# A change to a kernel

A Trainium2 kernel in Tile for eight cores. Each change is traced through the code before it is run; then its result is given, and at the end why.

## The inputs

From the reference program:

~~~python
kernel_name = 'mk_seq_postln_d1_jaxref_r4_e854fa'
~~~

The reference program's inputs, by name, type and shape, before any split over the cores:

~~~text
L0_attn_hidden_states: bfloat16 [2, 2048, 256]
L0_attn_Wq: bfloat16 [256, 256]
L0_attn_bq: bfloat16 [256]
L0_attn_Wk: bfloat16 [256, 256]
L0_attn_bk: bfloat16 [256]
L0_attn_Wv: bfloat16 [256, 256]
L0_attn_bv: bfloat16 [256]
L0_ffn_W_r: bfloat16 [256, 256]
L0_ffn_W_k: bfloat16 [256, 256]
L0_ffn_W_v: bfloat16 [256, 256]
L0_ffn_mu_r: bfloat16 [256]
L0_ffn_mu_k: bfloat16 [256]
~~~

## The kernel

This version passes the check below. Lines that stand in the diff are not repeated here, as marked.

~~~python
# ... lines 1 to 3 stand in the diff
import concourse.tile as tile
from concourse import mybir
BF = mybir.dt.bfloat16
F32 = mybir.dt.float32
ACT = mybir.ActivationFunctionType
ALU = mybir.AluOpType
# ... lines 10 to 16 stand in the diff
    inv = np.power(np.float32(10000.0), np.float32(-2.0) * np.arange(8, dtype=np.float32) / np.float32(16.0))
    ang = np.arange(S, dtype=np.float32)[:, None] * inv[None, :].astype(np.float32)
    cos, sin = np.repeat(np.cos(ang), 2, axis=1).T, np.repeat(np.sin(ang), 2, axis=1).T
    sgn = np.where(np.arange(16) % 2 == 0, -1.0, 1.0)[:, None]
    slot = np.concatenate([cos, sin * sgn], axis=0)
# ... lines 22 to 207 stand in the diff
            for ch in range(2):
                for dh in range(2):
                    nc.tensor.transpose(
                        ps[:, ch, dh * 128 : dh * 128 + 128], wf[n][:, dh, ch * 128 : ch * 128 + 128], ident
                    )
            t = cp.tile([128, 2, 256], BF, name=n + "T")
            nc.vector.tensor_copy(out=t[:], in_=ps[:])
            if i is None:
                wT[n] = t
                return
            cur = cp.tile([128, 2, 256], BF, name=n + "cur")
            prv = cp.tile([128, 2, 256], BF, name=n + "prv")
            muf = cp.tile([128, 2], F32, name=n + "mu")
            muc = cp.tile([128, 2], F32, name=n + "muc")
# ... lines 222 to 402 stand in the diff
~~~

## The check

Each version is built for the chip and then run in the instruction-level simulator with its race detector on. The run must end, and the outputs must be finite and agree with the reference within bounds. A version can fail by a data race, a semaphore race, a deadlock, NaN or inf, wrong values, a read of memory that it has not written, or a refusal by the build. The simulator fills memory that was never written with NaN and refuses most reads of bytes that still belong to an earlier tile. Tile gives a tile its slot at its first write; tiles of one tag take their slots in the order in which the code first writes them, while other ready work may be reordered; a deadlock over slots is found when the kernel is built.

## Change 1, to the kernel above

~~~diff
--- before.py
+++ after.py
@@ -1,3 +1,4 @@
+import contextlib
 import numpy as np
 import ml_dtypes
 import concourse.bass as bass
@@ -10,7 +11,7 @@
 GROUPS = [list(range(8))]
 S = 2048
 D = 256
-EXT = 514
+NA = 386
 def input_shard_spec():
     return {"L0_attn_hidden_states": ("core_a", None, None)}
 def _rope():
@@ -22,186 +23,193 @@
     return np.tile(slot, (4, 1)).astype(np.float32)
 def _tables():
     tab = _rope()
-    t, p = np.meshgrid(np.arange(16), np.arange(128), indexing="ij")
-    tabk = tab[:, (16 * p + t).reshape(-1)]
-    tabq = np.zeros((4, 128, EXT), np.float32)
+    tabe = np.zeros((4, 128, 2), np.float32)
     mask = np.ones((4, 2, 1), np.float32)
     for c in range(4):
-        rows = np.concatenate([np.arange(512), [127, -1]]) + 512 * c
-        tabq[c] = tab[:, rows % S]
+        tabe[c] = tab[:, np.array([512 * c + 127, (512 * c - 1) % S])]
     mask[0, 1, 0] = 0.0
     m = np.arange(128)
     ident = np.eye(128, dtype=np.float32)
     dup = ((m[:, None] // 32 == m[None, :] // 32) & (m[:, None] % 16 == m[None, :] % 16)).astype(np.float32)
-    return tabk, tabq, mask, np.concatenate([ident, dup], axis=1)
+    return tab, tabe, mask, np.concatenate([ident, dup], axis=1)
 def kernel(tc, ins, outs):
     nc = tc.nc
     x = ins["L0_attn_hidden_states"]
     out = outs[0]
     bf = ml_dtypes.bfloat16
-    tabk_np, tabq_np, mask_np, const_np = _tables()
-    tabk_d = nc.inline_tensor(tabk_np.astype(bf), name="tabk")
-    tabq_d = nc.inline_tensor(tabq_np.astype(bf), name="tabq")
+    tab_np, tabe_np, mask_np, const_np = _tables()
+    tab_d = nc.inline_tensor(tab_np.astype(bf), name="ropetab")
+    tabe_d = nc.inline_tensor(tabe_np.astype(bf), name="ropeext")
     mask_d = nc.inline_tensor(mask_np, name="maskx")
     const_d = nc.inline_tensor(const_np.astype(bf), name="constm")
-    import contextlib
+    PE, AC, DV = mybir.EngineType.PE, mybir.EngineType.Activation, mybir.EngineType.DVE
     with contextlib.ExitStack() as st:
         cp = st.enter_context(tc.sbuf_pool(name="cp", bufs=1))
-        pp = st.enter_context(tc.sbuf_pool(name="pp", bufs=4))
+        pp = st.enter_context(tc.sbuf_pool(name="pp", bufs=5))
         wk = st.enter_context(tc.sbuf_pool(name="wk", bufs=2))
         ps_sc = st.enter_context(tc.psum_pool(name="ps_sc", bufs=2))
         ps_av = st.enter_context(tc.psum_pool(name="ps_av", bufs=1))
         ps_mi = st.enter_context(tc.psum_pool(name="ps_mi", bufs=1))
-        nc.scalar.preload_act_table_set("natural_log_exp_and_others")
         pid = nc.sync.partition_id()
-        c4 = pid % 4
-        x_sb = cp.tile([128, 16, D], BF, name="x_sb")
-        xr = x[0].rearrange("(p t) d -> p t d", t=16)
+        xs = [cp.tile([128, 4, D], BF, name=f"xs{s}") for s in range(4)]
+        tab = [cp.tile([128, 512], BF, name=f"tab{s}") for s in range(4)]
         wq = cp.tile([128, 2, D], BF, name="wq")
         wkk = cp.tile([128, 2, D], BF, name="wkk")
         wv = cp.tile([128, 2, D], BF, name="wv")
         const = cp.tile([128, 256], BF, name="const")
         brow = cp.tile([1, 2, 256], BF, name="brow")
-        tabk = cp.tile([128, S], BF, name="tabk")
-        tabq = cp.tile([128, EXT], BF, name="tabq")
+        tabe = cp.tile([128, 2], BF, name="tabe")
         maskx = cp.tile([2, 1], F32, name="maskx")
-        xq = cp.tile([128, 4, D], BF, name="xq")
         xe = cp.tile([2, D], BF, name="xe")
         bvb = cp.tile([128, D], BF, name="bvb")
         mu = cp.tile([128, 2, 2], BF, name="mu")
         wf = {n: cp.tile([128, 2, D], BF, name=n) for n in ("W_r", "W_k", "W_v")}
+        offs = [nc.sync.snap(((pid + s) % 4) * 512) for s in range(4)]
+        def load_slab(s):
+            nc.sync.dma_start(
+                out=xs[s][:], in_=x[0][bass.ds(offs[s], 512), :].rearrange("(t p) d -> p t d", p=128)
+            )
+        def load_tab(s):
+            nc.sync.dma_start(out=tab[s][:], in_=tab_d[:, bass.ds(offs[s], 512)])
         nc.scalar.dma_start(out=const[:], in_=const_d[:, :])
-        nc.sync.dma_start(out=x_sb[:, 0:4, :], in_=xr[:, 0:4, :])
+        nc.scalar.dma_start(out=wq[:], in_=ins["L0_attn_Wq"].rearrange("(h p) d -> p h d", p=128))
         nc.scalar.dma_start(out=wkk[:], in_=ins["L0_attn_Wk"].rearrange("(h p) d -> p h d", p=128))
-        nc.scalar.dma_start(out=wq[:], in_=ins["L0_attn_Wq"].rearrange("(h p) d -> p h d", p=128))
-        nc.gpsimd.dma_start(out=brow[:, 0, :], in_=ins["L0_attn_bq"][None, :])
-        nc.gpsimd.dma_start(out=brow[:, 1, :], in_=ins["L0_attn_bk"][None, :])
-        nc.sync.dma_start(
-            out=xq[:], in_=x[0][bass.ds(c4 * 512, 512), :].rearrange("(t p) d -> p t d", p=128)
-        )
-        nc.sync.dma_start(out=tabq[:], in_=tabq_d[bass.ds(c4, 1), :, :].rearrange("o p f -> (o p) f"))
-        nc.scalar.dma_start(out=tabk[:, 0:512], in_=tabk_d[:, 0:512])
-        nc.sync.dma_start(out=x_sb[:, 4:8, :], in_=xr[:, 4:8, :])
-        nc.scalar.dma_start(out=tabk[:, 512:], in_=tabk_d[:, 512:])
+        nc.scalar.dma_start(out=brow[:, 0, :], in_=ins["L0_attn_bq"][None, :])
+        nc.scalar.dma_start(out=brow[:, 1, :], in_=ins["L0_attn_bk"][None, :])
+        nc.scalar.preload_act_table_set("natural_log_exp_and_others")
+        load_slab(0)
+        c4 = nc.sync.snap(pid % 4)
+        nc.sync.dma_start(out=xe[0:1, :], in_=x[0][bass.ds(offs[0] + 127, 1), :])
+        nc.sync.dma_start(out=xe[1:2, :], in_=x[0][bass.ds(offs[3] + 511, 1), :])
+        load_tab(0)
+        nc.sync.dma_start(out=tabe[:], in_=tabe_d[bass.ds(c4, 1), :, :].rearrange("o p f -> (o p) f"))
         nc.scalar.dma_start(out=wv[:], in_=ins["L0_attn_Wv"].rearrange("(h p) d -> p h d", p=128))
-        nc.sync.dma_start(out=xe[0:1, :], in_=x[0][bass.ds(c4 * 512 + 127, 1), :])
-        nc.sync.dma_start(out=xe[1:2, :], in_=x[0][bass.ds(((pid + 3) % 4) * 512 + 511, 1), :])
+        for s in range(1, 4):
+            load_slab(s)
+            load_tab(s)
         nc.sync.dma_start(out=maskx[:], in_=mask_d[bass.ds(c4, 1), :, :].rearrange("o p f -> (o p) f"))
-        nc.sync.dma_start(out=x_sb[:, 8:16, :], in_=xr[:, 8:16, :])
-        nc.gpsimd.dma_start(out=bvb[:], in_=ins["L0_attn_bv"][None, :].to_broadcast([128, D]))
-        for i, n in enumerate(("mu_r", "mu_k")):
-            nc.gpsimd.dma_start(out=mu[:, i, :], in_=ins["L0_ffn_" + n].rearrange("(h p) -> p h", p=128))
-        for n in ("W_r", "W_k", "W_v"):
-            nc.gpsimd.dma_start(out=wf[n][:], in_=ins["L0_ffn_" + n].rearrange("(h p) d -> p h d", p=128))
         ident = const[:, 0:128]
         dup = const[:, 128:256]
         one = cp.tile([1, 1], BF, name="one")
-        nc.vector.memset(one[:], 1.0)
         eps = cp.tile([128, 1], F32, name="eps")
-        nc.vector.memset(eps[:], 1e-5)
         vaug = cp.tile([128, 16, 16, 32], BF, name="vaug")
-        nc.gpsimd.memset(vaug[:], 1.0)
+        wst = {n: cp.tile([128, 2, 4, 128], BF, name="wst" + n) for n in "kq"}
+        bst = cp.tile([1, 2, 4, 128], BF, name="bst")
+        bcol = cp.tile([128, 8], F32, name="bcol")
+        xT = [cp.tile([128, 2, 512], BF, name=f"xT{s}") for s in range(4)]
+        xeT = cp.tile([128, 2, 2], BF, name="xeT")
+        KT = [[cp.tile([128, 512], BF, name=f"KT{g}{s}") for s in range(4)] for g in range(4)]
+        QTA = [cp.tile([128, NA], BF, name=f"QTA{g}") for g in range(4)]
+        QTB = cp.tile([128, 4, 128], BF, name="QTB")
+        xbv = cp.tile([128, 4, D], F32, name="xbv")
+        xbve = cp.tile([2, D], F32, name="xbve")
+        mv1 = cp.tile([128, 4, 2], F32, name="mv1")
+        rs1 = cp.tile([128, 4], F32, name="rs1")
+        mv2 = cp.tile([128, 3, 2], F32, name="mv2")
+        rs2 = cp.tile([128, 3], F32, name="rs2")
         def stack(src, dst, eng):
             eng.tensor_copy(out=dst[:, :, 0:16], in_=src)
             s2 = src.rearrange("p a (i two) -> p a i two", two=2)
             d2 = dst[:, :, 16:32].rearrange("p a (i two) -> p a i two", two=2)
             eng.tensor_copy(out=d2[:, :, :, 0], in_=s2[:, :, :, 1])
             eng.tensor_copy(out=d2[:, :, :, 1], in_=s2[:, :, :, 0])
-        wst = {}
-        for n, w, eng in (("k", wkk, nc.vector), ("q", wq, nc.gpsimd)):
-            t = cp.tile([128, 2, 4, 128], BF, name="wst" + n)
+        def stack_w(n, w, eng):
             stack(
                 w[:].rearrange("p h (a e) -> p (h a) e", e=16),
-                t[:].rearrange("p h g (a e) -> p (h g a) e", e=32),
+                wst[n][:].rearrange("p h g (a e) -> p (h g a) e", e=32),
                 eng,
             )
-            wst[n] = t
-        bst = cp.tile([1, 2, 4, 128], BF, name="bst")
-        stack(
-            brow[:].rearrange("p h (a e) -> p (h a) e", e=16),
-            bst[:].rearrange("p h g (a e) -> p (h g a) e", e=32),
-            nc.vector,
-        )
-        bps = ps_mi.tile([128, 8], F32, tag="mi", name="bps")
-        for i in range(2):
+        stack_w("k", wkk, nc.gpsimd)
+        nc.gpsimd.memset(vaug[:, 0:4, :, 16:32], 1.0)
+        nc.gpsimd.memset(vaug[:, 4:16, :, 16:32], 1.0)
+        nc.gpsimd.memset(mv1[:], 1.0)
+        nc.gpsimd.dma_start(out=bvb[:], in_=ins["L0_attn_bv"][None, :].to_broadcast([128, D]))
+        for i, n in enumerate(("mu_r", "mu_k")):
+            nc.gpsimd.dma_start(out=mu[:, i, :], in_=ins["L0_ffn_" + n].rearrange("(h p) -> p h", p=128))
+        for n in ("W_r", "W_k", "W_v"):
+            nc.gpsimd.dma_start(out=wf[n][:], in_=ins["L0_ffn_" + n].rearrange("(h p) d -> p h d", p=128))
+        for t in (1, 2, 3, 0):
+            nc.gpsimd.tensor_add(out=xbv[:, t, :], in0=xs[0][:, t, :], in1=bvb[:])
+        nc.gpsimd.tensor_add(out=xbve[:], in0=xe[:], in1=bvb[0:2, :])
+        def transpose_slab(s):
+            ps = ps_mi.tile([128, 2, 512], BF, tag="mi", name="tps")
+            for t in range(4):
+                for h in range(2):
+                    nc.tensor.transpose(
+                        ps[:, h, 128 * t : 128 * t + 128], xs[s][:, t, h * 128 : (h + 1) * 128], ident
+                    )
+            nc.vector.tensor_copy(out=xT[s][:], in_=ps[:])
+        def proj_k(g, s, pool=None, tag="mi"):
+            ps = (pool or ps_mi).tile([128, 512], F32, tag=tag, name="kps")
+            for h in range(2):
+                nc.tensor.matmul(ps[:], lhsT=wst["k"][:, h, g, :], rhs=xT[s][:, h, :], start=h == 0, stop=h == 1)
+            nc.vector.scalar_tensor_tensor(
+                out=KT[g][s][:], in0=ps[:], scalar=bcol[:, 4 + g : 5 + g], in1=tab[s][:], op0=ALU.add, op1=ALU.mult
+            )
+        qtmp = {}
+        def proj_qa1(g, pool=None, tag="mi"):
+            ps = (pool or ps_mi).tile([128, NA], F32, tag=tag, name="qps")
+            for rhs, lo, n in ((xT[0], 0, 384), (xeT, 384, 2)):
+                for h in range(2):
+                    r = rhs[:, h, 128:512] if n == 384 else rhs[:, h, :]
+                    nc.tensor.matmul(
+                        ps[:, lo : lo + n], lhsT=wst["q"][:, h, g, :], rhs=r, start=h == 0, stop=h == 1
+                    )
+            t = wk.tile([128, NA], BF, tag="qtmp", name="qtmp")
+            qtmp[g] = t
+            for lo, n, tb in ((0, 384, tab[0][:, 128:512]), (384, 2, tabe[:])):
+                nc.vector.scalar_tensor_tensor(
+                    out=t[:, lo : lo + n],
+                    in0=ps[:, lo : lo + n],
+                    scalar=bcol[:, g : g + 1],
+                    in1=tb,
+                    op0=ALU.add,
+                    op1=ALU.mult,
+                )
+        def proj_qa2(g, pool=None, tag="mi", eng=None):
+            ps = (pool or ps_mi).tile([128, NA], F32, tag=tag, name="qps2")
+            nc.tensor.matmul(ps[:], lhsT=dup, rhs=qtmp[g][:], start=True, stop=True)
+            if eng is nc.scalar:
+                nc.scalar.copy(out=QTA[g][:], in_=ps[:])
+            else:
+                nc.vector.tensor_copy(out=QTA[g][:], in_=ps[:])
+        def proj_qb1():
+            ps = ps_mi.tile([128, 4, 128], F32, tag="mi", name="qbps")
             for g in range(4):
-                nc.tensor.matmul(
-                    bps[:, 4 * i + g : 4 * i + g + 1], lhsT=bst[:, i, g, :], rhs=one[:], start=True, stop=True
-                )
-        bcol = cp.tile([128, 8], F32, name="bcol")
-        nc.vector.tensor_copy(out=bcol[:], in_=bps[:])
-        def transpose_rows(dst, srcs, eng):
-            n = sum(s.shape[0] for s in srcs)
-            pt = ps_sc.tile([128, 2, n], BF, tag="sc", name="tps")
-            for h in range(2):
-                o = 0
-                for s in srcs:
-                    r = s.shape[0]
-                    nc.tensor.transpose(pt[:, h, o : o + r], s[:, h * 128 : (h + 1) * 128], ident[:r, :r])
-                    o += r
-            if eng is nc.scalar:
-                eng.copy(out=dst, in_=pt[:])
-            else:
-                eng.tensor_copy(out=dst, in_=pt[:])
-        xT = cp.tile([128, 2, S], BF, name="xT")
-        xqT = cp.tile([128, 2, EXT], BF, name="xqT")
-        transpose_rows(xT[:, :, 0:512], [x_sb[:, t, :] for t in range(4)], nc.vector)
-        transpose_rows(xqT[:, :, 0:512], [xq[:, t, :] for t in range(4)], nc.scalar)
-        transpose_rows(xqT[:, :, 512:514], [xe[:]], nc.vector)
-        for q in range(1, 4):
-            transpose_rows(
-                xT[:, :, 512 * q : 512 * q + 512],
-                [x_sb[:, t, :] for t in range(4 * q, 4 * q + 4)],
-                nc.scalar if q == 2 else nc.vector,
-            )
-        KT = [cp.tile([128, S], BF, name=f"KT{g}") for g in range(4)]
-        QT = [cp.tile([128, EXT], BF, name=f"QT{g}") for g in range(4)]
-        def proj_k(g, ch, pool, tag):
-            ps = pool.tile([128, 512], F32, tag=tag, name="kps")
-            for h in range(2):
-                nc.tensor.matmul(
-                    ps[:], lhsT=wst["k"][:, h, g, :], rhs=xT[:, h, ch * 512 : ch * 512 + 512], start=h == 0, stop=h == 1
-                )
-            nc.vector.scalar_tensor_tensor(
-                out=KT[g][:, ch * 512 : ch * 512 + 512],
-                in0=ps[:],
-                scalar=bcol[:, 4 + g : 5 + g],
-                in1=tabk[:, ch * 512 : ch * 512 + 512],
-                op0=ALU.add,
-                op1=ALU.mult,
-            )
-        def proj_q(g, lo, n, pool, tag):
-            ps = pool.tile([128, n], F32, tag=tag, name="qps")
-            for h in range(2):
-                nc.tensor.matmul(
-                    ps[:], lhsT=wst["q"][:, h, g, :], rhs=xqT[:, h, lo : lo + n], start=h == 0, stop=h == 1
-                )
-            tmp = wk.tile([128, n], BF, tag="qtmp", name="qtmp")
-            nc.vector.scalar_tensor_tensor(
-                out=tmp[:], in0=ps[:], scalar=bcol[:, g : g + 1], in1=tabq[:, lo : lo + n], op0=ALU.add, op1=ALU.mult
-            )
-            ps2 = pool.tile([128, n], F32, tag=tag, name="qps2")
-            nc.tensor.matmul(ps2[:], lhsT=dup, rhs=tmp[:], start=True, stop=True)
-            nc.vector.tensor_copy(out=QT[g][:, lo : lo + n], in_=ps2[:])
-        def proj_v(t2, pool, tag):
-            ps = pool.tile([128, 2, 256], F32, tag=tag, name="vps")
-            for i in range(2):
-                t = 2 * t2 + i
                 for h in range(2):
                     nc.tensor.matmul(
-                        ps[:, i, :], lhsT=xT[:, h, t * 128 : t * 128 + 128], rhs=wv[:, h, :], start=h == 0, stop=h == 1
+                        ps[:, g, :], lhsT=wst["q"][:, h, g, :], rhs=xT[0][:, h, 0:128], start=h == 0, stop=h == 1
+                    )
+            t = wk.tile([128, 4, 128], BF, tag="qbtmp", name="qbtmp", bufs=1)
+            qtmp["B"] = t
+            for g in range(4):
+                nc.vector.scalar_tensor_tensor(
+                    out=t[:, g, :],
+                    in0=ps[:, g, :],
+                    scalar=bcol[:, g : g + 1],
+                    in1=tab[0][:, 0:128],
+                    op0=ALU.add,
+                    op1=ALU.mult,
+                )
+        def proj_qb2():
+            ps = ps_mi.tile([128, 512], F32, tag="mi", name="qbps2")
+            nc.tensor.matmul(ps[:], lhsT=dup, rhs=qtmp["B"][:].rearrange("p g n -> p (g n)"), start=True, stop=True)
+            nc.vector.tensor_copy(out=QTB[:].rearrange("p g n -> p (g n)"), in_=ps[:])
+        def proj_v(t2):
+            ps = ps_mi.tile([128, 2, 256], F32, tag="mi", name="vps")
+            for i in range(2):
+                s, t = divmod(2 * t2 + i, 4)
+                for h in range(2):
+                    nc.tensor.matmul(
+                        ps[:, i, :],
+                        lhsT=xT[s][:, h, t * 128 : t * 128 + 128],
+                        rhs=wv[:, h, :],
+                        start=h == 0,
+                        stop=h == 1,
                     )
             nc.vector.tensor_copy(
                 out=vaug[:, 2 * t2 : 2 * t2 + 2, :, 0:16], in_=ps[:].rearrange("p i (a e) -> p i a e", e=16)
             )
-        proj_q(0, 128, 386, ps_sc, "sc")
-        proj_k(0, 0, ps_sc, "sc")
-        for ch in range(1, 4):
-            proj_k(0, ch, ps_mi, "mi")
-            proj_v(2 * ch - 2, ps_mi, "mi")
-            proj_v(2 * ch - 1, ps_mi, "mi")
-        proj_v(6, ps_mi, "mi")
-        proj_v(7, ps_mi, "mi")
         wT = {}
         def ffn_weights(n, i):
             ps = ps_mi.tile([128, 2, 256], BF, tag="mi", name="wps")
@@ -222,181 +230,301 @@
             nc.gpsimd.tensor_copy(out=muf[:], in_=mu[:, i, :])
             nc.gpsimd.tensor_scalar(out=muc[:], in0=mu[:, i, :], scalar1=-1.0, scalar2=1.0, op0=ALU.mult, op1=ALU.add)
             for ch in range(2):
-                nc.gpsimd.tensor_scalar(
-                    out=cur[:, ch, :], in0=t[:, ch, :], scalar1=muf[:, ch : ch + 1], scalar2=None, op0=ALU.mult
-                )
-                nc.gpsimd.tensor_scalar(
-                    out=prv[:, ch, :], in0=t[:, ch, :], scalar1=muc[:, ch : ch + 1], scalar2=None, op0=ALU.mult
-                )
+                for o, m in ((cur, muf), (prv, muc)):
+                    nc.gpsimd.tensor_scalar(
+                        out=o[:, ch, :], in0=t[:, ch, :], scalar1=m[:, ch : ch + 1], scalar2=None, op0=ALU.mult
+                    )
             wT[n] = (cur, prv)
         ctxT = {}
-        def attention(blk, lo, n, feed):
-            per_bank = 512 // n
-            banks = []
-            for g in range(4):
-                for k0 in range(0, 16, per_bank):
-                    for h in range(4):
-                        banks.append([(g, k, h) for k in range(k0, min(16, k0 + per_bank))])
-            av = {}
-            fed = 0
-            ngrp = (len(banks) + 2) // 3
-            for i in range(0, len(banks), 3):
-                grp = banks[i : i + 3]
-                nb = len(grp)
-                w = len(grp[0]) * n
-                sc = ps_sc.tile([128, 3, 512], F32, tag="sc", name="sc")
-                for b, units in enumerate(grp):
-                    for u, (g, k, h) in enumerate(units):
-                        nc.tensor.matmul(
-                            sc[:, b, u * n : u * n + n],
-                            lhsT=KT[g][32 * h : 32 * h + 32, k * 128 : k * 128 + 128],
-                            rhs=QT[g][32 * h : 32 * h + 32, lo : lo + n],
-                            start=True,
-                            stop=True,
-                        )
-                pt = pp.tile([128, 3, w], BF, tag="pt", name="pt")
-                nc.scalar.activation(out=pt[:, 0:nb, :], in_=sc[:, 0:nb, 0:w], func=ACT.Exp, scale=0.25)
-                for b, units in enumerate(grp):
-                    for u, (g, k, h) in enumerate(units):
-                        if g not in av:
-                            av[g] = ps_av.tile([128, n], F32, tag="av", name="av")
-                        nc.tensor.matmul(
-                            av[g][32 * h : 32 * h + 32, :],
-                            lhsT=vaug[:, k, 4 * g + h, :],
-                            rhs=pt[:, b, u * n : u * n + n],
-                            start=k == 0,
-                            stop=k == 15,
-                        )
-                        if k == 15 and h == 3:
-                            t = wk.tile([128, n], BF, tag=f"ctxT{blk}{g}", name=f"ctxT{blk}{g}", bufs=1)
-                            nc.vector.tensor_copy(out=t[:], in_=av[g][:])
-                            ctxT[blk, g] = t
-                want = len(feed) * (i // 3 + 1) // ngrp
-                while fed < want:
-                    feed[fed]()
-                    fed += 1
-        xbv = cp.tile([128, 4, D], F32, name="xbv")
-        xbve = cp.tile([2, D], F32, name="xbve")
-        for t in range(4):
-            nc.gpsimd.tensor_add(out=xbv[:, t, :], in0=xq[:, t, :], in1=bvb[:])
-        nc.gpsimd.tensor_add(out=xbve[:], in0=xe[:], in1=bvb[0:2, :])
-        def layernorm(dst, src, r):
-            stt = wk.tile([128, 6], F32, tag="bn", name="bn")
-            mv = wk.tile([128, 2], F32, tag="mv", name="mv")
-            nc.vector.bn_stats(out=stt[:r, :], in_=src)
-            nc.vector.bn_aggr(out=mv[:r, :], in_=stt[:r, :])
-            rs = wk.tile([128, 1], F32, tag="rs", name="rs")
-            nc.scalar.activation(out=rs[:r, :], in_=mv[:r, 1:2], func=ACT.Ln, bias=eps[:r, :])
-            nc.scalar.activation(out=rs[:r, :], in_=rs[:r, :], func=ACT.Exp, scale=-0.5)
-            nc.vector.tensor_scalar(
-                out=dst, in0=src, scalar1=mv[:r, 0:1], scalar2=rs[:r, :], op0=ALU.subtract, op1=ALU.mult
-            )
-        def post_attn(blk, lo, r, resid):
+        hh = {}
+        x1s = {}
+        x1T = {"A": cp.tile([128, 2, 385], BF, name="x1TA"), "B": cp.tile([128, 2, 129], BF, name="x1TB")}
+        def rstd(dst, var):
+            nc.scalar.activation(out=dst, in_=var, func=ACT.Ln, bias=eps[: dst.shape[0], :])
+            nc.scalar.activation(out=dst, in_=dst, func=ACT.Exp, scale=-0.5)
+        def pa(lo, r, idx, resid):
             ps = ps_mi.tile([128, 4, 128], BF, tag="mi", name="cps")
             for g in range(4):
-                nc.tensor.transpose(ps[:r, g, :], ctxT[blk, g][:, lo : lo + r], ident)
+                nc.tensor.transpose(ps[:r, g, :], ctxT["A", g][:, lo : lo + r], ident)
             v = ps[:r].rearrange("p g (a e) -> p (g a) e", e=32)
             rd = wk.tile([128, 16], F32, tag="rd", name="rd")
             nc.vector.reciprocal(out=rd[:r, :], in_=v[:, :, 16])
-            hh = wk.tile([128, 16, 16], F32, tag="hh", name="hh")
+            t = wk.tile([128, 16, 16], F32, tag=f"hh{idx}", name=f"hh{idx}", bufs=1)
+            hh[idx] = t
             nc.vector.tensor_tensor(
-                out=hh[:r], in0=v[:, :, 0:16], in1=rd[:r, :].unsqueeze(2).to_broadcast([r, 16, 16]), op=ALU.mult
-            )
-            h2 = hh[:r].rearrange("p a e -> p (a e)")
+                out=t[:r], in0=v[:, :, 0:16], in1=rd[:r, :].unsqueeze(2).to_broadcast([r, 16, 16]), op=ALU.mult
+            )
+            h2 = t[:r].rearrange("p a e -> p (a e)")
             nc.vector.tensor_tensor(out=h2, in0=h2, in1=resid, op=ALU.add)
-            x1 = wk.tile([128, D], BF, tag="x1", name="x1", bufs=3)
-            layernorm(x1[:r, :], h2, r)
+            bn = wk.tile([128, 6], F32, tag="bn", name="bn")
+            nc.vector.bn_stats(out=bn[:r, :], in_=h2)
+            nc.vector.bn_aggr(out=mv1[:r, idx, :], in_=bn[:r, :])
+        def norm1(idx, r):
+            x1 = wk.tile([128, D], BF, tag=f"x1{idx}", name=f"x1{idx}", bufs=1)
+            x1s[idx] = x1
+            nc.vector.tensor_scalar(
+                out=x1[:r, :],
+                in0=hh[idx][:r].rearrange("p a e -> p (a e)"),
+                scalar1=mv1[:r, idx, 0:1],
+                scalar2=rs1[:r, idx : idx + 1],
+                op0=ALU.subtract,
+                op1=ALU.mult,
+            )
             return x1
-        x1T = {"A": cp.tile([128, 2, 385], BF, name="x1TA"), "B": cp.tile([128, 2, 129], BF, name="x1TB")}
-        def ext_rows():
-            x1 = post_attn("A", 384, 2, xbve[:])
-            nc.vector.tensor_scalar(
-                out=x1[0:2, :], in0=x1[0:2, :], scalar1=maskx[:], scalar2=None, op0=ALU.mult
-            )
+        def px_ext():
+            x1 = norm1(3, 2)
+            nc.vector.tensor_scalar(out=x1[0:2, :], in0=x1[0:2, :], scalar1=maskx[:], scalar2=None, op0=ALU.mult)
             ps = ps_mi.tile([128, 2, 2], BF, tag="mi", name="xps")
             for h in range(2):
                 nc.tensor.transpose(ps[:, h, :], x1[0:2, h * 128 : h * 128 + 128], ident[0:2, 0:2])
             nc.vector.tensor_copy(out=x1T["A"][:, :, 0:1], in_=ps[:, :, 0:1])
             nc.vector.tensor_copy(out=x1T["B"][:, :, 0:1], in_=ps[:, :, 1:2])
-        x1s = {}
-        def rows1(blk, j, t):
-            x1 = post_attn(blk, 128 * j, 128, xbv[:, t, :])
-            x1s[t] = x1
+        def px(j):
+            x1 = norm1(j, 128)
             ps = ps_mi.tile([128, 2, 128], BF, tag="mi", name="xps")
             for h in range(2):
                 nc.tensor.transpose(ps[:, h, :], x1[:, h * 128 : h * 128 + 128], ident)
-            nc.vector.tensor_copy(out=x1T[blk][:, :, 1 + 128 * j : 129 + 128 * j], in_=ps[:])
-        def rows2(blk, j, t, dst):
+            nc.vector.tensor_copy(out=x1T["A"][:, :, 1 + 128 * j : 129 + 128 * j], in_=ps[:])
+        def mixed(blk, j, n):
             xt = x1T[blk]
-            cur = [xt[:, h, 1 + 128 * j : 129 + 128 * j] for h in range(2)]
-            prv = [xt[:, h, 128 * j : 128 * j + 128] for h in range(2)]
-            ps = ps_mi.tile([128, 2, 256], F32, tag="mi", name="rkps")
-            for dh in range(2):
-                ops = [(wT["W_k"][0], cur, h) for h in range(2)] + [(wT["W_k"][1], prv, h) for h in range(2)]
-                for i, (w, a, h) in enumerate(ops):
-                    nc.tensor.matmul(
-                        ps[:, 1, dh * 128 : dh * 128 + 128],
-                        lhsT=w[:, h, dh * 128 : dh * 128 + 128],
-                        rhs=a[h],
-                        start=i == 0,
-                        stop=i == 3,
-                    )
-            ops = [(wT["W_r"][0], cur, h) for h in range(2)] + [(wT["W_r"][1], prv, h) for h in range(2)]
-            for i, (w, a, h) in enumerate(ops):
-                nc.tensor.matmul(ps[:, 0, :], lhsT=a[h], rhs=w[:, h, :], start=i == 0, stop=i == 3)
-            kr = wk.tile([128, 2, 128], BF, tag="kr", name="kr")
-            nc.vector.tensor_scalar(
-                out=kr[:].rearrange("p a b -> p (a b)"), in0=ps[:, 1, :], scalar1=0.0, scalar2=None, op0=ALU.max
-            )
-            ka = wk.tile([128, 2, 128], BF, tag="ka", name="ka")
-            nc.vector.tensor_tensor(out=ka[:], in0=kr[:], in1=kr[:], op=ALU.mult)
+            return [(wT[n][0], h, xt[:, h, 1 + 128 * j : 129 + 128 * j]) for h in range(2)] + [
+                (wT[n][1], h, xt[:, h, 128 * j : 128 * j + 128]) for h in range(2)
+            ]
+        rps, es, kas, ys = {}, {}, {}, {}
+        def r_mm(blk, j, pool=None, tag="mi"):
+            ps = (pool or ps_mi).tile([128, 256], F32, tag=tag, name="rps")
+            for i, (w, h, a) in enumerate(mixed(blk, j, "W_r")):
+                nc.tensor.matmul(ps[:], lhsT=a, rhs=w[:, h, :], start=i == 0, stop=i == 3)
+            rps[blk, j] = ps
+        def r_exp(blk, j):
             e = wk.tile([128, D], F32, tag="e", name="e")
-            nc.scalar.activation(out=e[:], in_=ps[:, 0, :], func=ACT.Exp, scale=-1.0)
+            nc.scalar.activation(out=e[:], in_=rps[blk, j][:], func=ACT.Exp, scale=-1.0)
+            es[blk, j] = e
+        def r_rec(blk, j):
+            e = es[blk, j]
             nc.vector.tensor_scalar(out=e[:], in0=e[:], scalar1=1e30, scalar2=1.0, op0=ALU.min, op1=ALU.add)
             nc.vector.reciprocal(out=e[:], in_=e[:])
-            vp = ps_mi.tile([128, 256], F32, tag="mi", name="vp")
+        def k_mm(blk, j, pool=None, tag="mi", eng=None):
+            ps = (pool or ps_mi).tile([128, 2, 128], F32, tag=tag, name="kps2")
+            for dh in range(2):
+                for i, (w, h, a) in enumerate(mixed(blk, j, "W_k")):
+                    nc.tensor.matmul(
+                        ps[:, dh, :], lhsT=w[:, h, dh * 128 : dh * 128 + 128], rhs=a, start=i == 0, stop=i == 3
+                    )
+            kr = wk.tile([128, 2, 128], BF, tag="kr", name="kr")
+            ka = wk.tile([128, 2, 128], BF, tag="ka", name="ka")
+            if eng is nc.scalar:
+                nc.scalar.activation(out=kr[:], in_=ps[:], func=ACT.Relu)
+                nc.scalar.activation(out=ka[:], in_=kr[:], func=ACT.Square)
+            else:
+                nc.vector.tensor_scalar(out=kr[:], in0=ps[:], scalar1=0.0, scalar2=None, op0=ALU.max)
+                nc.vector.tensor_tensor(out=ka[:], in0=kr[:], in1=kr[:], op=ALU.mult)
+            kas[blk, j] = ka
+        def v_mm(blk, j, x1, mv):
+            ps = ps_mi.tile([128, 256], F32, tag="mi", name="vps2")
             for h in range(2):
-                nc.tensor.matmul(vp[:], lhsT=ka[:, h, :], rhs=wT["W_v"][:, h, :], start=h == 0, stop=h == 1)
-            y = wk.tile([128, D], F32, tag="y", name="y")
-            nc.vector.tensor_tensor(out=y[:], in0=vp[:], in1=e[:], op=ALU.mult)
-            nc.vector.tensor_tensor(out=y[:], in0=y[:], in1=x1s[t][:], op=ALU.add)
-            layernorm(dst, y[:], 128)
+                nc.tensor.matmul(ps[:], lhsT=kas[blk, j][:, h, :], rhs=wT["W_v"][:, h, :], start=h == 0, stop=h == 1)
+            y = wk.tile([128, D], F32, tag=f"y{blk}{j}", name=f"y{blk}{j}", bufs=1)
+            ys[blk, j] = y
+            nc.vector.tensor_tensor(out=y[:], in0=ps[:], in1=es[blk, j][:], op=ALU.mult)
+            nc.vector.tensor_tensor(out=y[:], in0=y[:], in1=x1[:], op=ALU.add)
+            bn = wk.tile([128, 6], F32, tag="bn", name="bn")
+            nc.vector.bn_stats(out=bn[:], in_=y[:])
+            nc.vector.bn_aggr(out=mv, in_=bn[:])
+        def final_norm(dst, y, mv, rs):
+            nc.vector.tensor_scalar(out=dst, in0=y[:], scalar1=mv, scalar2=rs, op0=ALU.subtract, op1=ALU.mult)
         yA = cp.tile([128, 3, D], BF, name="yA")
         yB = cp.tile([128, D], BF, name="yB")
-        eA = cp.tile([128, 8, 3 * D], BF, name="eA")
+        eA = cp.tile([128, 8, 3, D], BF, name="eA")
         eB = cp.tile([128, 8, D], BF, name="eB")
         def gather(src, dst):
-            with tc.collective(replica_groups=GROUPS, shared_outs=[dst[:]], sems=1) as cc:
+            with tc.collective(replica_groups=GROUPS, shared_outs=[dst], sems=1) as cc:
                 (recv,) = cc.sems
-                inc = cc.remote_dma_broadcast_einops(dst[:], src, remote_sem=recv, repeat="R p f -> S p R f")
-                cc.wait_inc(recv, inc, acquire=[dst[:]])
+                inc = cc.remote_dma_broadcast_einops(dst, src, remote_sem=recv, repeat="R p f -> S p R f")
+                cc.wait_inc(recv, inc, acquire=[dst])
         ov = out.rearrange("b (c t p) d -> p (b c) t d", c=4, t=4, p=128)
-        def store(src, t0, nt):
-            s = src[:].rearrange("p r (t d) -> p r t d", d=D)
-            for r in range(8):
-                (nc.sync if r % 2 == 0 else nc.gpsimd).dma_start(out=ov[:, r, t0 : t0 + nt, :], in_=s[:, r, :, :])
-        feedA = []
-        feedA += [lambda: proj_q(1, 128, 386, ps_mi, "mi")]
-        for ch in range(4):
-            feedA.append(lambda ch=ch: proj_k(1, ch, ps_mi, "mi"))
-        feedA += [lambda: proj_q(2, 128, 386, ps_mi, "mi")]
-        for ch in range(4):
-            feedA.append(lambda ch=ch: proj_k(2, ch, ps_mi, "mi"))
-        feedA += [lambda: proj_q(3, 128, 386, ps_mi, "mi")]
-        for ch in range(4):
-            feedA.append(lambda ch=ch: proj_k(3, ch, ps_mi, "mi"))
-        for g in range(4):
-            feedA.append(lambda g=g: proj_q(g, 0, 128, ps_mi, "mi"))
-        feedA += [lambda: ffn_weights("W_r", 0), lambda: ffn_weights("W_k", 1), lambda: ffn_weights("W_v", None)]
-        attention("A", 128, 386, feedA)
-        feedB = [ext_rows]
+        groups = []
+        for blk, n in (("A", NA), ("B", 128)):
+            per = 512 // n
+            banks = [
+                [(blk, g, k, h) for k in range(k0, k0 + per)]
+                for g in range(4)
+                for k0 in range(0, 16, per)
+                for h in range(4)
+            ]
+            for i in range(0, len(banks), 3):
+                groups.append((blk, n, banks[i : i + 3]))
+        n_a = sum(1 for g in groups if g[0] == "A")
+        scs, pts, av = {}, {}, {}
+        def scores(i):
+            blk, n, banks = groups[i]
+            sc = ps_sc.tile([128, 3, 512], F32, tag="sc", name="sc")
+            scs[i] = sc
+            for u in range(len(banks[0])):
+                for b, units in enumerate(banks):
+                    _, g, k, h = units[u]
+                    p = slice(32 * h, 32 * h + 32)
+                    s, t = divmod(k, 4)
+                    nc.tensor.matmul(
+                        sc[:, b, u * n : u * n + n],
+                        lhsT=KT[g][s][p, t * 128 : t * 128 + 128],
+                        rhs=QTA[g][p, :] if blk == "A" else QTB[p, g, :],
+                        start=True,
+                        stop=True,
+                    )
+        def expo(i):
+            blk, n, banks = groups[i]
+            w = len(banks[0]) * n
+            pt = pp.tile([128, 3, w], BF, tag="pt", name="pt")
+            pts[i] = pt
+            nb = len(banks)
+            nc.scalar.activation(out=pt[:, 0:nb, :], in_=scs[i][:, 0:nb, 0:w], func=ACT.Exp, scale=0.25)
+        pend = []
+        def av_burst(i, flush=False):
+            if i is not None:
+                blk, n, banks = groups[i]
+                for u in range(len(banks[0])):
+                    for b, units in enumerate(banks):
+                        pend.append((units[u], i, b, u, n))
+            if not pend:
+                return
+            pend.sort(key=lambda q: q[0][:2])
+            cur = pend[0][0][:2]
+            while pend and pend[0][0][:2] == cur:
+                (blk, g, k, h), gi, b, u, n = pend.pop(0)
+                if (blk, g) not in av:
+                    av[blk, g] = ps_av.tile([128, n], F32, tag="av", name="av")
+                nc.tensor.matmul(
+                    av[blk, g][32 * h : 32 * h + 32, :],
+                    lhsT=vaug[:, k, 4 * g + h, :],
+                    rhs=pts[gi][:, b, u * n : u * n + n],
+                    start=k == 0,
+                    stop=k == 15,
+                )
+                if k == 15 and h == 3:
+                    t = cp.tile([128, n], BF, name=f"ctxT{blk}{g}")
+                    nc.vector.tensor_copy(out=t[:], in_=av[blk, g][:])
+                    ctxT[blk, g] = t
+        feed, pre = {}, {}
+        def at(slot, fn, before=False):
+            (pre if before else feed).setdefault(slot, []).append(fn)
+        early = [lambda: proj_v(0), lambda: proj_v(1)]
+        for s in range(1, 4):
+            early += [
+                lambda s=s: transpose_slab(s),
+                lambda s=s: proj_k(0, s),
+                lambda s=s: proj_v(2 * s),
+                lambda s=s: proj_v(2 * s + 1),
+            ]
+        for i, f in enumerate(early):
+            at(i, f)
+        later = []
+        for g in range(1, 4):
+            later += [lambda g=g: proj_qa1(g), lambda g=g: proj_qa2(g)]
+            later += [lambda g=g, s=s: proj_k(g, s) for s in range(4)]
+        later += [proj_qb1, proj_qb2]
+        later += [lambda: ffn_weights("W_r", 0), lambda: ffn_weights("W_k", 1), lambda: ffn_weights("W_v", None)]
+        for i, f in enumerate(later):
+            at(15 + 2 * i, f)
+        B0 = n_a
+        at(B0 + 2, lambda: pa(384, 2, 3, xbve[:]))
         for j in range(3):
-            feedB.append(lambda j=j: rows1("A", j, j + 1))
-            feedB.append(lambda j=j: rows2("A", j, j + 1, yA[:, j, :]))
-        feedB.append(lambda: gather(yA[:].rearrange("p t d -> p (t d)"), eA))
-        feedB.append(lambda: store(eA, 1, 3))
-        attention("B", 0, 128, feedB + [lambda: None] * 4)
-        rows1("B", 0, 0)
-        rows2("B", 0, 0, yB[:])
-        gather(yB[:], eB)
-        store(eB, 0, 1)
+            at(B0 + 3 + j, lambda j=j: pa(128 * j, 128, j, xbv[:, j + 1, :]))
+        at(B0 + 7, lambda: rstd(rs1[:], mv1[:, :, 1]), before=True)
+        at(B0 + 7, px_ext)
+        for j in range(3):
+            at(B0 + 7 + j, lambda j=j: px(j))
+            s = B0 + 10 + 3 * j
+            at(s, lambda j=j: r_mm("A", j))
+            at(s + 1, lambda j=j: r_exp("A", j), before=True)
+            at(s + 1, lambda j=j: k_mm("A", j))
+            at(s + 1, lambda j=j: r_rec("A", j))
+            at(s + 2, lambda j=j: v_mm("A", j, x1s[j], mv2[:, j, :]))
+        def finish_a():
+            rstd(rs2[:], mv2[:, :, 1])
+            for j in range(3):
+                final_norm(yA[:, j, :], ys["A", j], mv2[:, j, 0:1], rs2[:, j : j + 1])
+            gather(yA[:].rearrange("p t d -> p (t d)"), eA[:].rearrange("p r t d -> p r (t d)"))
+            for t in range(3):
+                nc.sync.dma_start(out=ov[:, :, t + 1, :], in_=eA[:, :, t, :])
+        at(B0 + 20, finish_a, before=True)
+        with tc.manual_schedule(engines={PE, AC, DV}):
+            nc.vector.memset(one[:], 1.0)
+            nc.vector.memset(eps[:], 1e-5)
+            stack_w("q", wq, nc.vector)
+            stack(
+                brow[:].rearrange("p h (a e) -> p (h a) e", e=16),
+                bst[:].rearrange("p h g (a e) -> p (h g a) e", e=32),
+                nc.vector,
+            )
+            bps = ps_av.tile([128, 8], F32, tag="av", name="bps")
+            for i in range(2):
+                for g in range(4):
+                    nc.tensor.matmul(
+                        bps[:, 4 * i + g : 4 * i + g + 1], lhsT=bst[:, i, g, :], rhs=one[:], start=True, stop=True
+                    )
+            nc.vector.tensor_copy(out=bcol[:], in_=bps[:])
+            tp = ps_sc.tile([128, 3, 1024], BF, tag="sc", name="tp0")
+            tv = tp[:, 0:1, :].rearrange("p o (h n) -> p (o h) n", h=2)
+            for t in range(4):
+                for h in range(2):
+                    nc.tensor.transpose(
+                        tv[:, h, 128 * t : 128 * t + 128], xs[0][:, t, h * 128 : (h + 1) * 128], ident
+                    )
+            nc.vector.tensor_copy(out=xT[0][:, 0, :], in_=tv[:, 0, :])
+            nc.scalar.copy(out=xT[0][:, 1, :], in_=tv[:, 1, :])
+            for h in range(2):
+                nc.tensor.transpose(tp[:, 1, 2 * h : 2 * h + 2], xe[:, h * 128 : (h + 1) * 128], ident[0:2, 0:2])
+            nc.vector.tensor_copy(out=xeT[:].rearrange("p h n -> p (h n)"), in_=tp[:, 1, 0:4])
+            proj_qa1(0, ps_sc, "sc")
+            proj_k(0, 0)
+            proj_qa2(0, ps_sc, "sc", nc.scalar)
+            scores(0)
+            for i in range(len(groups)):
+                for f in pre.get(i, ()):
+                    f()
+                expo(i)
+                if i + 1 < len(groups):
+                    scores(i + 1)
+                if i >= 1:
+                    av_burst(i - 1)
+                for f in feed.get(i, ()):
+                    f()
+            av_burst(len(groups) - 1)
+            while pend:
+                av_burst(None)
+            ps = ps_mi.tile([128, 4, 128], BF, tag="mi", name="cpsB")
+            for g in range(4):
+                nc.tensor.transpose(ps[:, g, :], ctxT["B", g][:], ident)
+            v = ps[:].rearrange("p g (a e) -> p (g a) e", e=32)
+            rd = wk.tile([128, 16], F32, tag="rd", name="rd")
+            nc.vector.reciprocal(out=rd[:], in_=v[:, :, 16])
+            hb = cp.tile([128, 16, 16], F32, name="hb")
+            nc.vector.tensor_tensor(
+                out=hb[:], in0=v[:, :, 0:16], in1=rd[:].unsqueeze(2).to_broadcast([128, 16, 16]), op=ALU.mult
+            )
+            h2 = hb[:].rearrange("p a e -> p (a e)")
+            nc.vector.tensor_tensor(out=h2, in0=h2, in1=xbv[:, 0, :], op=ALU.add)
+            bn = wk.tile([128, 6], F32, tag="bn", name="bn")
+            mvb = cp.tile([128, 2], F32, name="mvb")
+            rsb = cp.tile([128, 1], F32, name="rsb")
+            nc.vector.bn_stats(out=bn[:], in_=h2)
+            nc.vector.bn_aggr(out=mvb[:], in_=bn[:])
+            rstd(rsb[:], mvb[:, 1:2])
+            x1b = cp.tile([128, D], BF, name="x1b")
+            final_norm(x1b[:], h2, mvb[:, 0:1], rsb[:])
+            ps = ps_mi.tile([128, 2, 128], BF, tag="mi", name="xpsB")
+            for h in range(2):
+                nc.tensor.transpose(ps[:, h, :], x1b[:, h * 128 : h * 128 + 128], ident)
+            nc.vector.tensor_copy(out=x1T["B"][:, :, 1:129], in_=ps[:])
+            r_mm("B", 0, ps_sc, "sc")
+            r_exp("B", 0)
+            k_mm("B", 0, ps_sc, "sc", nc.scalar)
+            r_rec("B", 0)
+            mvc = cp.tile([128, 2], F32, name="mvc")
+            rsc = cp.tile([128, 1], F32, name="rsc")
+            v_mm("B", 0, x1b, mvc[:])
+            rstd(rsc[:], mvc[:, 1:2])
+            final_norm(yB[:], ys["B", 0], mvc[:, 0:1], rsc[:])
+        gather(yB[:], eB[:])
+        nc.sync.dma_start(out=ov[:, :, 0, :], in_=eB[:])
~~~

### Trace

1. The diff, in order.
   - Imports and constants: `contextlib` moves to the top; `EXT` gives way to `NA = 386`.
   - `_tables`: the permuted key table and the per-core query table become one table `tab` [128, 2048] and `tabe` [4,128,2].
   - Loads: `x_sb`/`xq` become four rotated slabs `xs[s]` with `tab[s]`, at `offs[s]`; `pp` goes from 4 to 5 buffers; DMA issue order changes.
   - Projections: `KT[g][s]`, `QTA[g]` and `QTB` are split; `proj_qa1/qa2/qb1/qb2` and `transpose_slab` use tags `mi` and `sc`.
   - Attention: `scores`, `expo`, `av_burst` and a slot table (`feed`, `pre`) replace `attention`. Post-attention is cut into `pa`, `px`, `r_mm`, `r_exp`, `r_rec`, `k_mm`, `v_mm`.
   - `gather` takes access patterns; `eA` becomes 4-D; the stores go to `nc.sync`.
   - `tc.manual_schedule(engines={PE, AC, DV})` fixes the order on three engines.

2. Rotated slabs. Does attention still see matching keys, values and rope? `offs[s] = ((pid+s)%4)*512` drives both `load_slab(s)` and `load_tab(s)`, so `KT[g][s]` gets the table of its own positions. `vaug` index `k = 4s+t` comes from `divmod(2*t2+i, 4)`; `scores` uses `divmod(k, 4)`. Both sides permute alike, and the sum over keys does not depend on order. Queries are slab 0: `tab[0][:,128:512]` for tiles 1 to 3, `tab[0][:,0:128]` for tile 0, and `tabe` for rows 512c+127 and 512c-1, matching `xe` at `offs[0]+127` and `offs[3]+511`. The largest offset is 1536, so 1536+512 = 2048 stays inside. Values agree.

3. PSUM space. `sc`: `[128,3,512]` F32 is 6144 B, 3 banks, times 2; `tp0` `[128,3,1024]` BF is also 6144 B. `av` takes 1 bank; the largest `mi` tiles, such as `[128,2,512]` BF and `[128,512]` F32, take 2048 B. 6+1+1 = 8 banks, exactly full.

4. SBUF, roughly: `cp` about 111 KB (`vaug` 16384, `KT` 16384, `eA` 12288, `xs` and `xT` 8192 each, the rest smaller), `pp` 5 × 3072 = 15 KB, `wk` about 18 KB. About 145 KB against 208 KiB.

5. Prologue slots under a fixed order. `bps` holds `av` until `bcol` is copied. `tp0` takes `sc` slot 0, `qps` slot 1, `kps` takes `mi`. `qps2` needs slot 0, whose last reader is the `xeT` copy, earlier on DVE. `scores(0)` needs slot 1, released by the two `scalar_tensor_tensor` ops of `proj_qa1`. `scores(1)` needs slot 0, released by `nc.scalar.copy(out=QTA[g][:]...)`, before `expo(0)` on ACT. No cycle.

6. Bank sharing in the prologue: `tv[:, 0, :]` is read by DVE and `tv[:, 1, :]` by ACT, both in the first 2 KiB bank of `tp`. Is that a collision? The Trainium skill (PSUM) says two readers on one bank and quadrant do collide. Both accesses belong to one tile, and Tile serializes two engines on a same-bank pair within a tensor. The cost is time, not correctness.

7. Steady loop. `expo(i)`, `scores(i+1)`, `av_burst(i-1)`, then feeds. `scores(i+1)` reuses the slot of `scs[i-1]`, released by `expo(i-1)`, which is earlier. A: 4×16×4 = 256 banks, so 86 groups; B: 64 banks, so 22; total 108, `n_a = 86`.
   - Group 21 holds A g0's last bank and two of g1. `av_burst(21)` sorts and pops only ("A",0); the two left over go in `av_burst(22)`. So `pt[21]` lives one burst longer; five slots cover that.
   - The `k == 15 and h == 3` copy must be last of its g. A runs k then h. In B, bank 15 (k0=12, h3) stands in group 5; group 10 holds banks 30, 31 (h2, h3) with u outside, so (15,3) closes; group 15 ends on h3; group 21 is bank 63 alone. Each `start=k==0` clears one quadrant per h, once.
   - `av["A",1]` waits for the copy of `av["A",0]`, earlier on DVE.

8. Does each feed land before its use, which in a traced order decides whether unwritten bytes are read?
   - `KT[0][1]`: feed 3; first used by group 5 (bank 16), scored at i=4. `KT[0][2]`: feed 7, scored at i=9. `KT[0][3]`: feed 11, group 16 at i=15.
   - `vaug` k=0: feed 0, burst 0 at i=1. k=2: feed 1, burst 2 at i=3. k=4: feed 4, burst 5 at i=6. k=8: feed 8, burst 10 at i=11. k=14: feed 13, burst 18 at i=19.
   - g=1: `qa1` at 15, `qa2` at 17, `proj_k(1,0)` at 19; group 21 is scored at i=20. That is the tightest, and it holds. `KT[1][1]` at 21, needed at i=25. g=2 completes its first needs at 31, needed at i=41; g=3 at 43, needed at i=63.
   - `QTB` at 53, needed at i=85; `wT` by 59.

9. Block B feeds. `ctxT["A",3]` is written in `av_burst(85)` at i=86 = B0; `pa` starts at B0+2. `mv1` is filled by B0+5 and `rs1` is made at B0+7 before `px_ext`. Does `rstd(rs1[:], mv1[:, :, 1])` read rows never written, since idx 3 has two rows? `nc.gpsimd.memset(mv1[:], 1.0)` covers them. `finish_a` sits at B0+20 = 106, below 108, so it runs; the last `v_mm` is at B0+18.

10. Single `mi` slot across slots: `r_mm("A", j)` holds it from slot s until `r_exp` in `pre` of s+1. Any `mi` write between? Slot s (B0+10, 13, 16) holds only `r_mm`, and `scores`/`av_burst` use other tags. `k_mm` follows `r_exp`. `later` ends at 59. No slot cycle.

11. Accumulation bits: `k_mm` finishes dh=0 before `start` of dh=1 in the same bank; the Trainium skill (PSUM) says a start clears bits, not data, so the finished half survives. `proj_qa1` and `proj_v` run in the same closed order. Row tiles: in `scores` each bank holds one h, so different row tiles write different banks.

12. Unwritten bytes: `vaug` columns 16:32 come from two memsets covering k 0:4 and 4:16, columns 0:16 from `proj_v`; `expo` reads `0:nb, 0:w` only. `x1T["B"]` column 0 comes from `px_ext`, columns 1:129 in the tail. Tail `r_mm` and `k_mm` take two `sc` slots, freed by the last exps.

13. Operand legality: GpSimd touches only SBUF (`wkk`, `xbv`, `mv1`, `vaug`). Narrow PSUM writes are transposes only, with even counts; `tp[:, 1, 2*h : 2*h+2]` starts on 4 bytes. Relu and Square go to ACT; should the loaded set lack one, a load is placed before it.

14. Gather: `eA` merged `(t d)` is [128,8,768], the old shape. The three stores read `eA[:, :, t, :]` after `acquire=[dst]`, on the same bytes. Collective calls now sit inside `manual_schedule` for the first, outside for the second; the printed lines show no PE, ACT or DVE work that the first wait must precede in order to finish on any core. How the builder treats a snapped offset's range is not shown.

15. Weighing: no fault found. The riskiest new access is `scores(21)` at i=20 on `KT[1][0]`, closed by `at(15 + 2 * i, f)` putting `proj_k(1,0)` at 19. What remains is builder behaviour around `snap` and the collective in the manual region. The forecast is a pass.

Verdict before the run: it passes the check (chance of passing: 77 in 100).

### Result

The version passed the check.

## Why change 1 passed

A near version deadlocked:

~~~text
concourse.bass_interp.DeadlockException: Deadlock detected!
Tile av_1525 (needed by I-1526, InstMatmult from kernel.py::396) is waiting for a slot of tag 'av' (without tag= or offset=, a tile's tag is its name) of pool 'ps_av' (bufs=1); all of that tag's slots are held by av_1319.
If the tiles on a line above must be live at the same time, raise bufs= for their tag or give some of them another tag.
Core 0, ins I-1527, InstMatmult from kernel.py::396 deadlocked waiting for instruction I-1526, InstMatmult from kernel.py::396 to start in instruction I-1527
[cut]
~~~

From that version to this one:

~~~diff
--- before.py
+++ after.py
@@ -389,4 +389,5 @@
             if not pend:
                 return
+            pend.sort(key=lambda q: q[0][:2])
             cur = pend[0][0][:2]
             while pend and pend[0][0][:2] == cur:
~~~

The place that could most easily break is the single `av` slot at a change of `g` inside one score group. `ps_av` has `bufs=1`, so `av["B",1]` cannot start until the `ctxTB0` copy of `av["B",0]`, and that copy needs the unit with `k == 15 and h == 3`.

In block B a bank holds four `k` of one head, and each `g` has 16 banks. B's group 5 therefore holds bank 15 (g0, h3, k 12 to 15) beside banks 16 and 17 (g1). `av_burst` appends with `u` outside, so `pend` reads g0 k12, g1, g1, g0 k13, g1, g1 and so on.

Without the sort, the burst pops g0 k12 and stops at g1. The next burst begins on g1 and first writes `av["B",1]`, while g0 k13 to 15 sit behind it on PE, whose order `tc.manual_schedule` fixes. That gives the near version's message: `av_1525` waits for the slot held by `av_1319`. In block A a bank holds one unit, so the append order is already sorted and no older unit is overtaken; the two tiles are therefore `av["B",1]` and `av["B",0]`.

`pend.sort(key=lambda q: q[0][:2])` is stable and moves all g0 units ahead, so the first burst finishes g0 and emits its copy before any g1 unit. The rule is in the message and in `bufs=1`.

On a chip. No chip run of this version is shown, and a pass in the simulator leaves that open.

The trace in hindsight. The forecast was right. Step 7 decided it, but only partly: it credits the sort at A's group 21, where the append order is already g0, g1, g1 and nothing would change without it. In B it says bank 15 "stands in group 5" and does not run that burst, where the sort alone keeps the single slot safe. Its group 10 also leaves out bank 32 of g2, which straddles g1 and g2 in the same way and needs the sort too. Step 8 calls `KT[1][0]` (feed 19, scored at i=20) the tightest, but by its own list `KT[0][1]` (feed 3, scored at i=4) and `vaug` k=0 (feed 0, burst at i=1) have the same margin of one slot. The other counts hold: banks, slot times and B0 = 86 recount.

Step 13's remark on table loading is conditional. Step 14 left the snapped range and the collective inside the manual region open; the pass settles that the build and simulator accept both.

To carry over. When bursts on a fixed-order engine share a one-buffer accumulator tag, run the pending list at each group that straddles two accumulators, in every block, and check that all units of the older one come first.
